# A change to a kernel

A Trainium2 kernel in raw Bass. Each change is traced through the code before it is run; then its result is given, and at the end why.

## The inputs

From the reference program:

~~~python
kernel_name = 'mk_decoder_preln_d2_seqx_r8_6d664f'
~~~

The reference program's inputs, by name, type and shape:

~~~text
x: float32 [2, 512, 128]
ctx_768: float32 [2, 77, 96]
L0_attn_cons_vec: float32 [16]
L0_attn_Wq: float32 [128, 128]
L0_attn_bq: float32 [128]
L0_attn_Wk: float32 [128, 128]
L0_attn_bk: float32 [128]
L0_attn_Wv: float32 [128, 128]
L0_attn_bv: float32 [128]
L0_attn_cg_W: float32 [128, 16]
L0_attn_cg_b: float32 [16]
L0_attn_am_W: float32 [16, 16]
L0_attn_am_b: float32 [16]
L0_attn_ca_Win: float32 [128, 384]
L0_attn_ca_bin: float32 [384]
L0_attn_ca_Wout: float32 [128, 128]
L0_attn_ca_bout: float32 [128]
L0_attn_mc_Win: float32 [128, 384]
L0_attn_mc_bin: float32 [384]
L0_attn_mc_Wout: float32 [128, 128]
L0_attn_mc_bout: float32 [128]
L0_attn_Wo: float32 [128, 128]
L0_attn_bo: float32 [128]
L0_xattn_Wq: float32 [128, 128]
L0_xattn_bq: float32 [128]
L0_xattn_Wk: float32 [96, 128]
L0_xattn_bk: float32 [128]
L0_xattn_Wv: float32 [96, 128]
L0_xattn_bv: float32 [128]
L0_xattn_Wo: float32 [128, 128]
L0_xattn_bo: float32 [128]
L0_ffn_centroids: float32 [8, 128]
L0_ffn_routing_bias: float32 [8]
L0_ffn_Wfc_r: float32 [8, 512, 128]
L0_ffn_Wproj_r: float32 [8, 128, 512]
L0_ffn_Wfc_sh: float32 [2, 512, 128]
L0_ffn_Wproj_sh: float32 [2, 128, 512]
L1_attn_qkv_w: float32 [384, 128]
L1_attn_qkv_b: float32 [384]
L1_attn_proj_w: float32 [128, 128]
L1_attn_proj_b: float32 [128]
L1_xattn_Wq: float32 [128, 128]
L1_xattn_bq: float32 [128]
L1_xattn_Wk: float32 [96, 128]
L1_xattn_bk: float32 [128]
L1_xattn_Wv: float32 [96, 128]
L1_xattn_bv: float32 [128]
L1_xattn_W1: float32 [128, 256]
L1_xattn_b1: float32 [256]
L1_xattn_W2: float32 [256, 128]
L1_xattn_b2: float32 [128]
L1_ffn_Wg: float32 [16, 128]
L1_ffn_W1: float32 [16, 128, 128]
L1_ffn_W2: float32 [16, 64, 128]
L1_ffn_Ws1: float32 [128, 256]
L1_ffn_Ws2: float32 [128, 128]
~~~

## The kernel

This version passes the check below. Parts that the changes do not touch are left out, as marked.

~~~python
from contextlib import ExitStack
import numpy as np
import concourse.bass as bass
from concourse import mybir
F32 = mybir.dt.float32
BF16 = mybir.dt.bfloat16
F32R = mybir.dt.float32r
ALU = mybir.AluOpType
ACT = mybir.ActivationFunctionType
AX = mybir.AxisListType
P = 128
D = 128
NB, S = 2, 512
# ... lines 14 to 23 left out
class Sems:
    def __init__(self, nc, ctx):
        self.nc, self.ctx, self.made = nc, ctx, {}
# ... lines 27 to 32 left out
class Chain:
    def __init__(self, eng, sem):
        self.eng, self.sem, self.n = eng, sem, 0
# ... lines 36 to 39 left out
class LayerNorm:
    def __init__(self, K, tag, banks=(0, 1)):
        self.K, self.tag, self.banks = K, tag, banks
        self.stats_done = K.sem(f"{tag}_stats_done")
        self.aggr_done = K.sem(f"{tag}_aggr_done")
        self.std_ready = K.sem(f"{tag}_std_ready")
        self.rstd_ready = K.sem(f"{tag}_rstd_ready")
        self.xn_ready = K.sem(f"{tag}_xn_ready")
        self.turned = K.sem(f"{tag}_turned")
        self.h_ready = K.sem(f"{tag}_h_ready")
        self.h_by_dve = K.sem(f"{tag}_h_by_dve")
    def table(self, act):
        K, nc = self.K, self.K.nc
        nc.scalar.activation(K.warm[:, :], K.eps[:, :], ACT.Sqrt)
    def stats(self, dve, b):
        K, nc = self.K, self.K.nc
# ... lines 56 to 61 left out
        K, nc = self.K, self.K.nc
# ... lines 63 to 70 left out
        K, nc = self.K, self.K.nc
# ... lines 72 to 78 left out
        K, nc = self.K, self.K.nc
# ... lines 80 to 83 left out
    def evacuate(self, act, b, bank=None):
        K, nc = self.K, self.K.nc
        bank = self.banks[b] if bank is None else bank
# ... lines 87 to 92 left out
    def turn(self, pe, b, bank=None):
        K, nc = self.K, self.K.nc
        bank = self.banks[b] if bank is None else bank
# ... lines 96 to 107 left out
class Job:
    stride = None
    def __init__(self, q, k, v, rows, heads, hd, b, key_tiles, q0, k0, out, scale, width, mparts, after=()):
        self.q, self.k, self.v, self.rows = q, k, v, rows
        self.heads, self.hd, self.b, self.key_tiles, self.q0, self.k0 = heads, hd, b, key_tiles, q0, k0
        self.out, self.scale, self.width, self.mparts = out, scale, width, mparts
        self.after = after
        self.after_v = self.after_b = ()
        self.G = len(heads)
        self.keys = sum(n for _, n in key_tiles)
        self.stride = self.stride or self.keys
        if self.keys > 512 // self.G:
            self.a_blocks = [([qt], [[j], [j + 1]]) for j in range(0, self.G, 2) for qt in range(TPB)]
        else:
            self.a_blocks = [([qt, qt + 1], [list(range(self.G))] * 2) for qt in range(0, TPB, 2)]
        self.units = [(kt, j) for kt in range(len(key_tiles)) for j in range(self.G)]
# ... lines 124 to 129 left out
    def max_rows(self, part):
        row, h0 = self.rows + part, self.heads[0]
        return self.by_tile(self.q[row:row + 1, h0:h0 + self.G, :].rearrange("r h t -> r (h t)"))
# ... lines 133 to 137 left out
class PairJob(Job):
    SIDE, STEP, PARTS = 64, 8, 6
    def columns(self, heads, tile, mx):
        pair = heads[0][0] // 2
        return mx[:, tile, pair:self.G:self.G // 2]
# ... lines 143 to 148 left out
    def max_rows(self, part):
        pair = self.heads[0] // 2
        return self.by_tile(self.q[self.PARTS + self.STEP * part::self.SIDE, pair:pair + self.G // 2, :]
                            .rearrange("r h t -> r (h t)"))
class CrossJob(Job):
# ... lines 154 to 161 left out
    def products(self, heads, q0):
        g = self.heads[0] // 4
        return [(0, self.G * CTX_PAD, self.q[:, g, q0:q0 + P], self.k[:, g, :, self.k0:self.k0 + CTX_PAD])]
class StripJob(Job):
    def __init__(self, q, k, v, strip, b, out, scale, mparts, first=0, count=4):
        super().__init__(q, k, v, 32, list(range(4 * strip + first, 4 * strip + first + count)), 8, b, KEY_TILES, b * S,
                         b * S, out, scale, 32, mparts)
        self.strip, self.first = strip, first
# ... lines 170 to 175 left out
    def max_rows(self, part):
        row = 32 * self.first + 8 * (3 - self.strip) + part
        return self.by_tile(self.q[row:row + 32 * (self.G - 1) + 1:32, self.strip, self.q0:self.q0 + S])
class Attention:
# ... lines 180 to 184 left out
    A_BANK, B_BANK, O_BANK = 0, 4, 7
    def __init__(self, K, tag, jobs, lead, lead_blocks, probs, osb, negmax, prologue=(), extras=None, held=(), evacuate_on_vector=False,
                 busy=(0, 0, 7), within=0):
        self.evacuate_on_vector, self.within = evacuate_on_vector, within
        self.K, self.jobs, self.lead, self.lead_blocks = K, jobs, lead, lead_blocks
# ... lines 190 to 203 left out
        for u, job in enumerate(jobs):
            self.landed_at.append(32 + (self.landed_at[u - lead - 1] if u > lead else 0))
# ... lines 206 to 208 left out
        for u, job in enumerate(jobs):
# ... lines 210 to 212 left out
            for i, (kt, j) in enumerate(job.units):
                self.unit_at[u, i] = g
                g += 1
                if j == job.G - 1:
                    self.group_end.append((g - 1, u, kt))
# ... lines 218 to 220 left out
        extras = extras or {}
        self.order = list(prologue)
        self._schedule(extras, held)
        self.order = [x for step in self.order for x in (step, *extras.get(("after", step), []))]
        self._keep_busy(*busy)
        self.free_at, self.count, self.bank_of, uses = {}, {}, {}, []
        for step in self.order:
            read = self.read_when(step)
            if read:
# ... lines 230 to 232 left out
                uses.append(read)
# ... lines 234 to 239 left out
        return self.counted(self.misc_read) if step[0] in "MT" else None
    def _schedule(self, extras, held):
        order, jobs = self.order, self.jobs
        todo, late = list(self.group_end), []
        g = 0
        def flush(upto, jobs_to=len(jobs)):
            for at, step in [x for x in late if x[0] <= upto]:
                order.append(step)
                late.remove((at, step))
            while todo and todo[0][0] <= upto - self.V_LAG and todo[0][1] < jobs_to:
                _, u, kt = todo.pop(0)
                order.append(("V", u, kt))
                if kt == len(jobs[u].key_tiles) - 1:
                    order.append(("E", u, 0))
                    late.append((upto + self.T_LAG, ("T", u, 0)))
        starts = [0, *held, len(jobs)]
        for first, end in zip(starts, starts[1:]):
# ... lines 257 to 265 left out
            for n, (u, i) in enumerate(units):
# ... lines 267 to 269 left out
                while issued < wanted:
                    v, at = blocks[issued]
                    order.append(("A", v, at))
# ... lines 273 to 281 left out
                if u in whole:
                    order.append(("M", u, 0))
                    whole = []
                order.append(("B", u, i))
# ... lines 286 to 292 left out
    def _keep_busy(self, first, each, bank):
        order, count, ramp = [], first, first > 0
        for step in self.order:
            ramp = (ramp or step[0] == "K") and step[0] != "V"
            if step[0] == "A" and ramp:
                order += [("K", count, bank)] if count else []
                count = each
            order.append(step)
        self.order = order
    def mx(self, u):
        G = self.jobs[u].G
        return self.max_columns(u).rearrange("p (j t) -> p t j", j=G)
    def max_columns(self, u):
        return self.negmax[:, u % (self.lead + 1), 0:TPB * self.jobs[u].G]
    def slot_free(self, pe, step):
        before = self.free_at[step][0]
# ... lines 309 to 312 left out
    def extra_tensor(self, pe, step):
        pass
# ... lines 315 to 320 left out
    def tensor(self, pe):
        K, nc, ps = self.K, self.K.nc, self.K.ps
        for step in self.order:
            kind, u, i = step
            if kind == "K":
                keep_busy(K, i, u)
                continue
            if kind not in "AMBVET":
                self.extra_tensor(pe, step)
                continue
            job = self.jobs[u]
            if kind == "A":
                tiles, heads = job.a_blocks[i]
                n = self.a_at[u, i]
                if i == 0:
                    for s, value in job.after:
                        pe.wait_ge(s, value)
                self.slot_free(pe, step)
                keep_busy(K, self.bank_of[step], self.within)
# ... lines 340 to 346 left out
            elif kind == "M":
                pe.wait_ge(self.a_max_done, self.a_at[u, len(job.a_blocks) - 1] + 1)
                self.slot_free(pe, step)
                nc.tensor.transpose(ps[0:TPB * job.G, self.bank_of[step], 0:P], self.max_columns(u), K.ident[:, :]) \
# ... lines 351 to 365 left out
            elif kind == "V":
# ... lines 367 to 374 left out
                for j in range(job.G):
                    slot = g[j] % self.P_SLOTS
                    last = nc.tensor.matmul(
                        ps[job.width * j:job.width * (j + 1), self.O_BANK, :],
# ... lines 379 to 381 left out
            elif kind == "T":
                pe.wait_ge(self.o_evacuated, u + 1)
                self.slot_free(pe, step)
                rows = job.G * job.width
# ... lines 386 to 389 left out
    def vector(self, dve):
        nc, ps = self.K.nc, self.K.ps
        turned = 0
        for step in self.order:
# ... lines 394 to 398 left out
            if kind == "A":
# ... lines 400 to 408 left out
                else:
                    scores = scores.rearrange("p b (j k) -> p b j k", k=job.stride)[:, :, :, 0:job.keys]
                    maxima = self.mx(u)[:, tiles[0]:tiles[1] + 1, 0:job.G]
# ... lines 412 to 414 left out
            elif kind == "M":
                dve.wait_ge(self.m_first_part, u + 1)
                part = job.mparts[0:TPB * job.G, u % (self.lead + 1), :, :]
                first = part[:, 0, :] if part.dtype == BF16 else as_f32(part[:, 0, :])
                nc.vector.tensor_tensor(part[:, 1, :], ps[0:TPB * job.G, self.bank_of[step], 0:P], first, ALU.subtract) \
                    .then_inc(self.misc_read, 1)
            elif kind == "E" and self.evacuate_on_vector:
# ... lines 422 to 424 left out
                rows = job.G * job.width
                nc.vector.tensor_copy(self.osb[0:rows, u % 2, :], ps[0:rows, self.O_BANK, :])                     .then_inc(self.o_evacuated, 1)
            elif kind == "T":
# ... lines 428 to 430 left out
                hd, G, w = job.hd, job.G, job.width
                tile = ps[:, self.bank_of[step], 0:TPB * G * w].rearrange("p (t j w) -> p t j w", t=TPB, w=w)
                inv = self.K.inv[:, 0:TPB * G].rearrange("p (t j) -> p t j", t=TPB)
# ... lines 434 to 438 left out
                out = job.out[:, t0:t0 + TPB, h0 * hd:(h0 + G) * hd].rearrange("p t (j d) -> p t j d", d=hd)
                nc.vector.tensor_tensor(out, tile[:, :, :, 0:hd], inv.unsqueeze(3).broadcast_to([P, TPB, G, hd]),
                                        ALU.mult).then_inc(self.misc_read, 1)
    def scalar(self, act):
        nc, ps = self.K.nc, self.K.ps
        for step in self.order:
# ... lines 445 to 457 left out
                nc.scalar.activation(self.probs[0:size, g % self.P_SLOTS, :],
                                     ps[0:size, self.B_BANK + g % self.B_SLOTS, :],
                                     ACT.Exp, scale=scale).then_inc(self.probs_ready, 1)
            elif kind == "M":
                slot = u % (self.lead + 1)
                act.wait_ge(self.m_turned, u + 1)
                if u > self.lead:
                    act.wait_ge(self.m_landed[slot], self.landed_at[u - self.lead - 1])
                nc.scalar.copy(job.mparts[0:TPB * job.G, slot, 0, :], ps[0:TPB * job.G, self.bank_of[step], 0:P]) \
                    .then_inc(self.m_first_part, 1)
            elif kind == "E" and not self.evacuate_on_vector:
                act.wait_ge(self.pv_done, self.pv_at[u, len(job.key_tiles) - 1] + 1)
                if u >= 2:
                    act.wait_ge(self.o_turned, u - 1)
                rows = job.G * job.width
                nc.scalar.copy(self.osb[0:rows, u % 2, :], ps[0:rows, self.O_BANK, :]).then_inc(self.o_evacuated, 1)
    def sync(self, sp):
        for step in self.order:
            kind, u, i = step
            if kind not in "AMBVET":
                self.extra_sync(sp, step)
                continue
            if kind != "M":
                continue
            job = self.jobs[u]
            slot = u % (self.lead + 1)
            sp.wait_ge(self.misc_read, self.m_count(u))
            for part in range(2):
                dst, src = job.max_rows(part), job.mparts[0:TPB * job.G, slot, part, :]
                if src.dtype == F32R:
                    dst, src = as_f32(dst), as_f32(src)
                sp.dma_start(dst, src).then_inc(self.m_landed[slot], 16)
class Stacks:
    def __init__(self, K, tag, items, slots, bufs, bank):
        self.K, self.items, self.slots, self.bank = K, items, slots, bank
        self.full, self.rest, self.parts = bufs
        self.projected = K.sem(f"{tag}_projected")
        self.gate_done = K.sem(f"{tag}_gate_done")
        self.f_by_act = K.sem(f"{tag}_f_by_act")
        self.f_by_dve = K.sem(f"{tag}_f_by_dve")
        self.part1_done = K.sem(f"{tag}_part1_done")
        self.rest_done = K.sem(f"{tag}_rest_done")
        self.part2_done = K.sem(f"{tag}_part2_done")
        self.part3_done = K.sem(f"{tag}_part3_done")
        self.v_done = K.sem(f"{tag}_v_done")
        self.cut = [n for n, it in enumerate(items) if it["kind"] in "qk"]
        self.stacked = [K.sem(f"{tag}_stacked{i}") for i in range(len(self.cut))]
    def number(self, n, test):
        return sum(bool(test(it)) for it in self.items[:n + 1])
    def _m(self, n):
        return self.cut.index(n)
    def read_when(self, n):
        it = self.items[n]
        if it["kind"] == "v":
            return self.v_done, self.number(n, lambda x: x["kind"] == "v")
        if it["kind"] == "gate":
            return self.gate_done, self.number(n, lambda x: x["kind"] == "gate")
        if it.get("gated"):
            return self.f_by_dve, self.number(n, lambda x: x.get("gated"))
        return self.part1_done, self._m(n) + 1
    def stacked_when(self, n):
        parts = self.items[n]["parts"]
        return self.stacked[self._m(n)], 16 * parts * (parts + 1) // 2
    def v_when(self, n):
# ... lines 522 to 533 left out
        K, nc, it = self.K, self.K.nc, self.items[n]
        bank = self.bank(n)
# ... lines 536 to 544 left out
        K, nc, it = self.K, self.K.nc, self.items[n]
# ... lines 546 to 572 left out
        K, nc, it = self.K, self.K.nc, self.items[n]
        bank = self.bank(n)
# ... lines 575 to 620 left out
    def loads(self, n):
# ... lines 622 to 628 left out
        for size in range(count, 0, -1):
            for part in range(size):
                at = row + hd * (part if it["kind"] == "q" else size - 1 - part)
                places.append((part, it["stack"][at:at + hd, :, it["s0"]:it["s0"] + it["cols"]]))
# ... lines 633 to 666 left out
class Region:
    SIZE = 49152
    def __init__(self, sb):
        self.sb, self.users = sb, 0
# ... lines 671 to 685 left out
def attention_buffers(sb, tag, where):
    return (sb("probs_" + tag, [P, Attention.P_SLOTS, 512], F32, where), sb("osb_" + tag, [P, 2, 512], F32, where),
            sb("negmax_" + tag, [P, 5, TPB * 4], F32, where))
# ... lines 689 to 692 left out
def keep_busy(K, bank, count):
    for _ in range(count):
        K.nc.tensor.matmul(K.ps[:, bank, 3 * P:4 * P], K.squares[:, 0, :], K.squares[:, 1, :], start=True, stop=True,
                           skip_group_check=True)
def turn_tiles(nc, pe, K, src, bank0, ready, sem, first=0, count=NT):
# ... lines 698 to 712 left out
def decoder_kernel(nc, A, out):
    ctx = ExitStack()
    with ctx:
        K = Kernel()
        K.nc = nc
        K.sem = Sems(nc, ctx)
        def sb(name, shape, dt=F32, where=ctx):
            return where.enter_context(nc.sbuf_tensor(name, shape, dt))
        K.ps = ctx.enter_context(nc.psum_tensor("ps", [P, 8, 512], F32))
        K.x_tok = sb("x_tok", [P, NT, D])
        K.h_ft = sb("h_ft", [P, NB * S])
        K.xn = sb("xn", [P, NT, D])
        K.stats = sb("stats", [P, NT, 6])
        K.mv = sb("mv", [P, NT, 2])
        K.std = sb("std", [P, 2, NT])
        K.eps = sb("eps", [P, 1])
        K.warm = sb("warm", [P, 1])
        K.ident = sb("ident", [P, P])
        K.inv = sb("inv", [P, 64])
        K.by_strip = sb("columns_by_strip", [P, len(COLUMNS)])
        K.gate = sb("gate", [P, HALF])
# ... lines 734 to 742 left out
        K.squares = squares_sb
# ... lines 744 to 790 left out
        Q = QuantTiles(K, sb)
        X = CrossTiles(K, sb, W, row, y_ft)
        with ExitStack() as st:
            experts_gelu(K, sb, st, W, A, routing_b, wfc, wproj, h2, ffn0_loaded, nc, Q, X, weights, columns_sb, wide, ft_a, col, row,
                         (w1, w2, ws1, ws2, xw1, xw2), rest_loaded, first_sems)
        experts_sems = sorted(set(K.sem.made) - set(keep))
        with ExitStack() as st:
            outputs = quantised_attention(K, sb, st, row, Q, tok_a, ft_a, nc, quant_tiles, experts_sems)
        hid, up2, h2_last = silu_tiles
        tail = HeadsTail(K, sb, col, row, tok_a, ft_a, xw1, xw2, cross_tiles[0], h2_last, up2, (w1, ws1), rest_loaded,
                         W["L1_ffn_Wg"])
        ready = SiluConstants(K, sb)
        with ExitStack() as st:
            cross_attention_heads(K, sb, st, W, X, tok_a, nc, cross_tiles[1:], tail, ready, outputs)
        with ExitStack() as st:
            experts_silu(K, sb, st, W, w2, ws2, out, nc, Q, hid, tail, ready)
CAUSAL_W = 0.7
META_W = (0.9 - 0.8) / 0.2 * 0.3
class GatedAttention(Attention):
    lead_growth = 4
    FILL_BANK = 6
    def __init__(self, K, stk, stk_prologue, bufs, jobs, lead, prologue, extras, held, W, col, row, wide):
        self.wide = wide
        self.own_bank = {wide.TURN: 4, wide.Q: 5, wide.SCORES: 7}
        self.stk, self.stk_prologue, self.W, self.col, self.row = stk, stk_prologue, W, col, row
        self.tok_a, self.tok_b, self.ft_a, self.c_ft = bufs[3:]
        self.mix_read_act = K.sem("mix_read_act")
        self.mix_read_dve = K.sem("mix_read_dve")
        self.mix_ready = K.sem("mix_ready")
        self.mix_step = K.sem("mix_step")
# ... lines 821 to 827 stand in the diff
        for s in self.mixes:
            steps += (s[0], s[2]) in (("C", 1), ("D", 1))
            self.step_at[s] = steps
    def read_when(self, step):
        kind, u, i = step
        if kind == "P" and u >= self.stk_prologue:
            return self.stk.read_when(u)
        if kind in "CD":
            return self.counted(self.mix_read_act if i == 0 else self.mix_read_dve)
        if kind == "X":
            return None if i in self.own_bank else self.wide.freed(u, i)
        return super().read_when(step)
    def read(self, step):
        return self.free_at[step][1]
    def last_turned(self, eng, b, meta):
        u = max(n for n, j in enumerate(self.jobs) if j.b == b and j.meta == meta)
        eng.wait_ge(*self.free_at["T", u, 0][1])
    def extra_tensor(self, pe, step):
        K, nc, ps, bank = self.K, self.K.nc, self.K.ps, self.bank_of.get(step)
        kind, b, i = step
        if kind == "P":
            if b >= self.stk_prologue:
                self.slot_free(pe, step)
            if b == self.stk_prologue:
                pe.wait_ge(*self.late_loaded)
            if b == 7:
                self.ln.wait_half(pe, 1)
            if self.stk.items[b].get("meta") is not None:
                pe.wait_ge(self.c_ready, self.stk.items[b]["meta"] + 1)
            self.stk.pe_project(pe, b)
            if b == self.stk_prologue - 1:
                self.ln.turn(pe, 1)
        if kind == "W":
            pe.wait_ge(*self.read(("D", b, 0)))
            nc.tensor.matmul(ps[:, self.FILL_BANK, :], self.W["L0_attn_mc_Wout"][:, :],
                             self.ft_a[:, b * S:(b + 1) * S], start=True, stop=True).then_inc(self.wide.n["meta_done"], 1)
        if kind == "X":
            if bank is not None:
                self.slot_free(pe, step)
            self.wide.tensor(pe, b, i, self.own_bank.get(i, bank))
        if kind not in "CD":
            return
        half = slice(b * S, (b + 1) * S)
        self.slot_free(pe, step)
        if i == 0 or (kind, i) == ("C", 2):
            self.last_turned(pe, b, kind == "D")
            src = self.tok_b if i == 0 else self.tok_a
            for t in range(TPB):
                last = nc.tensor.transpose(ps[:, bank, t * P:(t + 1) * P], src[:, b * TPB + t, :], K.ident[:, :])
        elif i == 1:
            pe.wait_ge(*self.read((kind, b, 0)))
            w = self.W["L0_attn_ca_Wout" if kind == "C" else "L0_attn_mc_Wout"]
            last = nc.tensor.matmul(ps[:, bank, :], w[:, :], self.ft_a[:, half], start=True, stop=True)
        else:
            pe.wait_ge(self.c_ready, NB + b + 1)
            for t in range(TPB):
                last = nc.tensor.matmul(ps[:, bank, t * P:(t + 1) * P],
                                        self.ft_a[:, b * S + t * P:b * S + (t + 1) * P],
                                        self.W["L0_attn_Wo"][:, :], start=True, stop=True, skip_group_check=True)
        last.then_inc(self.mix_ready, 1)
    def extra_scalar(self, act, step):
        kind, b, i = step
        if kind == "P":
            self.stk.act_first(act, b)
# ... lines 892 to 906 left out
        elif kind in "CD" and i == 0:
# ... lines 908 to 913 left out
        K, nc = self.K, self.K.nc
        kind, b, i = step
# ... lines 916 to 921 left out
        if kind not in "CD" or i == 0:
# ... lines 923 to 952 left out
        K, nc, stk = self.K, self.K.nc, self.stk
# ... lines 954 to 966 left out
        kind, n, _ = step
# ... lines 968 to 972 left out
def gated_attention(K, sb, st, A, W, col, row, packed, tok_a, ft_a, w_ident, x_loaded, w_loaded, gated_tiles, wide, wfc, wproj,
# ... lines 974 to 989 left out
    def q_or_k(kind, w, b, stack, hd, parts, h=None, **more):
        weights, bias = W["L0_attn_" + w][:, :], "L0_attn_" + w.replace("W", "b")
        items.append(dict(kind=kind, w=weights, sides=PAIR_SIDES if parts == 3 else 1,
                          bias=(col_at if parts == 3 else col)[bias], h=h or K.h_ft, t0=b * S, cols=S, s0=0,
                          stack=stack[:, b, :, :], hd=hd, parts=parts, **more))
    def v_of(w, b, v, hd, h=None, **more):
        items.append(dict(kind="v", w=W["L0_attn_" + w][:, :], bias=row["L0_attn_" + w.replace("W", "b")],
# ... lines 997 to 999 left out
    for b in range(NB):
        q_or_k("k", "Wk", b, k16, 8, 3, step=8, filled=(made_k, 1))
        items.append(dict(kind="gate", w=W["L0_attn_cg_W"][:, :], bias=gate_bias[:, :], h=K.h_ft, t0=b * S,
# ... lines 1003 to 1012 left out
    PROLOGUE, PROLOGUE_CUTS = 4, 2
    stk = Stacks(K, "stk0", items, 2, stack_buffers(sb, "0", 2, st),
                 lambda n: 2 + n if n < PROLOGUE else att.bank_of["P", n, 0])
    def jobs_of(kind, b, first):
# ... lines 1017 to 1021 left out
        for g, count in groups:
# ... lines 1023 to 1030 left out
            out.append(job)
        return out
    jobs = []
# ... lines 1034 to 1038 left out
    def item_steps(first, n, at, extras, gap=2):
        for i in range(n):
            extras.setdefault(2 * (at + gap * i), []).append(("P", first + i, 0))
            extras.setdefault(2 * (at + gap * i + 1), []).append(("Q", first + i, 0))
            extras.setdefault(2 * (at + gap * i + 2), []).append(("R", first + i, 0))
    extras = {}
    item_steps(4, 3, 1, extras)
    item_steps(7, 4, 12, extras)
    item_steps(11, 3, 40, extras)
    for i in range(3):
        extras.setdefault(2 * (46 + i), []).append(("C", 0, i))
    item_steps(14, 3, 50, extras)
    for at, step in ((168, ("C", 1, 0)), (170, ("C", 1, 1)), (172, ("C", 1, 2)), (174, ("P", 17, 0)),
                     (175, ("P", 18, 0))):
        extras.setdefault(at, []).append(step)
    held = 15
    extras["held", held] = [("Q", 17, 0), ("Q", 18, 0), ("R", 17, 0), ("R", 18, 0), ("P", 19, 0)] + [("D", 0, 0), ("D", 0, 1), ("D", 0, 2), ("K", 8, 7)]
    extras["end"] = [("D", 1, 0)]
    prologue = [("P", n, 0) for n in range(PROLOGUE)]
    last_gated = max(u for u, j in enumerate(jobs) if j.out is tok_a)
    extras["after", ("E", last_gated, 0)] = [("F", last_gated, 0), ("F", last_gated, 1)]
    X = WideCross
    extras.setdefault(100, []).append(("X", 0, X.KV))
    extras["held", held] += [("X", 0, X.NORM)]
    extras["after", ("A", held, 1)] = [("X", 0, X.TURN)]
    extras["after", ("A", held, 3)] = [("X", 0, X.Q)]
    extras["after", ("A", held + 1, 1)] = [("X", 0, X.SCORES)]
    extras["after", ("M", held + 1, 0)] = [("K", 4, 3)]
    for at, step in ((178, X.PROBS), (182, X.VALUES), (186, X.OUT), (191, X.STATS2)):
        extras.setdefault(at, []).append(("X", 0, step))
    extras["after", ("E", len(jobs) - 1, 0)] = [("X", 0, X.TURN2)]
    extras["after", ("T", len(jobs) - 1, 0)] = [("X", 0, X.LOW), ("X", 0, X.RAW)]
    extras["end"] += [("K", 4, 7), ("W", 1, 0), ("K", 6, 7), ("X", 0, X.FIRST)]
    prologue[2:2] = [("Q", 0, 0)]
    prologue += [("Q", 2, 0), ("L", 0, 0), ("L", 2, 0)]
    bufs = (*attention_buffers(sb, "0", st), tok_a, tok_b, ft_a, c_ft)
    att = GatedAttention(K, stk, PROLOGUE, bufs, jobs, 2, prologue, extras, (held,), W, col, row, wide)
    def load_experts(act, i):
        tile, name = ((wfc, "L0_ffn_Wfc"), (wproj, "L0_ffn_Wproj"))[i]
        act.dma_start(tile[:, :, :], A[name]).then_inc(ffn0_loaded, 16)
    att.load_experts = load_experts
    att.experts_loaded = ffn0_loaded
    ln = LayerNorm(K, "ln0")
    x_second = K.sem("x_second")
    gate_ready, gate_sum = K.sem("gate_ready"), K.sem("gate_sum")
    late_loaded = K.sem("late_loaded")
    att.ln = ln
    jobs[0].after = [*jobs[0].after, (ln.h_by_dve, 1)]
    att.cleared = (made_v, 5)
    att.late_loaded = (late_loaded, 16 * (len(packed) - 3))
    FIRST_BUSY = 22
    squares = packed[0][0]
    x_tiles = A["x"].rearrange("b (t p) d -> p (b t) d", p=P)
    def whole(tile):
        return tile[:, :] if len(tile.shape) == 2 else tile[:, :, :]
    with nc.Block() as block:
        @block.sync
        def _(sp):
            sp.dma_start(K.x_tok[:, 0:TPB, :], x_tiles[:, 0:TPB, :]).then_inc(x_loaded, 16)
            sp.dma_start(squares[:, 0:FIRST_SQUARES, :], A["squares"][:, 0:FIRST_SQUARES, :]).then_inc(w_loaded, 16)
            for tile, name in packed[1:4]:
                src = A[name] if tile.shape[0] == A[name].shape[0] else A[name].broadcast_to(list(tile.shape))
                sp.dma_start(whole(tile), src).then_inc(w_loaded, 16)
            sp.dma_start(squares[:, FIRST_SQUARES:, :], A["squares"][:, FIRST_SQUARES:, :]).then_inc(late_loaded, 16)
            for tile, name in packed[4:]:
                src = A[name] if tile.shape[0] == A[name].shape[0] else A[name].broadcast_to(list(tile.shape))
                sp.dma_start(whole(tile), src).then_inc(late_loaded, 16)
            att.sync(sp)
        @block.scalar
        def _(act):
# ... lines 1109 to 1116 left out
            att.scalar(act)
# ... lines 1118 to 1135 left out
        def _(pe):
            pe.wait_ge(w_ident, 3)
            for _ in range(FIRST_BUSY):
                nc.tensor.matmul(K.ps[:, att.FILL_BANK, 3 * P:4 * P], K.ident[:, :], K.ident[:, :], start=True, stop=True,
# ... lines 1140 to 1147 left out
            keep_busy(K, att.FILL_BANK, 4)
            ln.wait_half(pe, 0)
            att.tensor(pe)
        @block.vector
        def _(dve):
# ... lines 1153 to 1164 left out
            att.vector(dve)
def attention_block(nc, att):
    with nc.Block() as block:
        @block.sync
        def _(sp):
            att.sync(sp)
        @block.scalar
        def _(act):
            att.scalar(act)
        @block.tensor
        def _(pe):
            att.tensor(pe)
        @block.vector
        def _(dve):
            att.vector(dve)
# ... lines 1180 to 1190 left out
class WideCross:
# ... lines 1192 to 1194 left out
    def __init__(self, K, sb, W, col, row, y_ft, tok_a, ft_a, h2, wfc, routing_b):
        self.wfc, self.routing_b = wfc, routing_b
        self.first = sb("first_expert", [P, 2, 512], F32R)
        self.raw, self.biased = sb("raw", [P, NT, self.EXPERTS]), sb("biased", [P, NT, self.EXPERTS])
        self.K, self.W, self.col, self.row, self.y_ft = K, W, col, row, y_ft
        self.tok_a, self.ft_a, self.h2 = tok_a, ft_a, h2
        self.k = sb("k_all", [P, NB * CTX_LEN])
        self.v = sb("v_all", [CTX_LEN, NB, D])
        self.red = sb("red_all", [P, 3, NT])
        self.ln, self.ln2 = LayerNorm(K, "ln1"), LayerNorm(K, "ln2")
        self.n = {x: K.sem("x0_" + x) for x in (
            "kv_done", "k_out", "v_out", "q_done", "q_out", "s_done", "max_done", "shifted", "exp_done", "sum_done",
            "inverted", "normed", "turned", "p_out", "o_done", "o_out", "bias_added", "y_done", "added", "h_high",
            "h_low", "residual", "raw_done", "raw_out", "biased", "w_high", "w_low", "meta_done")}
# ... lines 1209 to 1221 left out
        K, nc, n, W = self.K, self.K.nc, self.n, self.W
# ... lines 1223 to 1273 left out
        K, nc, n = self.K, self.K.nc, self.n
# ... lines 1275 to 1304 left out
        K, nc, n, red = self.K, self.K.nc, self.n, self.red
# ... lines 1306 to 1390 left out
class QuantTiles:
    BANK = (2, 4, 6)
    def __init__(self, K, sb):
        self.v = sb("v_q", [P, NB, TPB, 16, 32])
        self.wT = sb("wqT", [P, 4, D])
        self.bias = sb("qkv_bias", [1, 3, D])
        self.ones_row = sb("ones_row", [1, 512])
        self.ones = sb("ones_rows", [6, P])
        self.round = sb("plus_round", [P, 1])
        self.ends = sb("x_ends", [P, 2, NB])
        self.strip = sb("strip_rows", [P, 2, 4, 4])
        self.picked = sb("strip_picked", [P, 2, 4])
        self.bounds = sb("strip_bounds", [P, 2, 2, 4])
        self.ident = sb("ident_bf16", [P, P], BF16)
# ... lines 1405 to 1441 left out
class CrossTiles:
    def __init__(self, K, sb, W, row, y_ft):
        keys = NB * CTX_LEN
        self.K, self.W, self.row, self.y_ft = K, W, row, y_ft
        self.q = sb("qs_x", [P, 4, NB * S], F32R)
        self.k = sb("ks_x", [P, 4, 4, NB * CTX_PAD], F32R)
        self.v = sb("v_x", [P, NB, 1, 16, 32])
        self.full = sb("full_kx", [P, keys])
        self.parts = sb("parts_kx", [P, 2, keys], F32R)
        self.n = {x: K.sem("kx_" + x) for x in ("made", "projected", "full", "first", "second", "v_out", "stacked")}
# ... lines 1452 to 1464 left out
        K, nc, keys = self.K, self.K.nc, NB * CTX_LEN
# ... lines 1466 to 1472 left out
        K, nc = self.K, self.K.nc
# ... lines 1474 to 1483 left out
        K, nc = self.K, self.K.nc
# ... lines 1485 to 1798 left out
class Ranges:
    NEG_MIN, MAX, SCALE, INV, LOW, HIGH = range(6)
    def __init__(self, nc, tile, w):
        self.nc, self.tile, self.w = nc, tile, w
# ... lines 1803 to 1819 left out
        neg_min, top, scale, inv, zero, high = (t[:, i, :] for i in range(6))
        chain(vec.tensor_tensor(scale, top, neg_min, ALU.add))
        chain(vec.tensor_scalar(scale, scale, 1.0 / QMAX, 1e-8, ALU.mult, ALU.max))
        chain(vec.reciprocal(inv, scale))
        chain(vec.tensor_tensor(zero, neg_min, inv, ALU.mult))
        chain(vec.tensor_scalar(zero, zero, ROUND, None, ALU.add))
        return vec.tensor_scalar(high, zero, -1.0, ROUND + QMAX, ALU.mult, ALU.add)
    def scaled(self, ops, dst, src, a=0):
        return ops.tensor_scalar(dst, src, self.column(self.INV, a), ROUND, ALU.mult, ALU.add)
    def ints(self, ops, dst, src, a=0):
        return ops.tensor_scalar(dst, src, ROUND, self.column(self.HIGH, a), ALU.subtract, ALU.min)
    def rounded(self, chain, dst, src, a=0):
        chain(self.nc.vector.tensor_scalar(dst, src, self.column(self.INV, a), ROUND, ALU.mult, ALU.add))
        return self.nc.vector.tensor_scalar(dst, dst, self.column(self.LOW, a), self.column(self.HIGH, a), ALU.max,
                                            ALU.min)
    def value(self, dst, src, a=0):
        return self.nc.vector.tensor_scalar(dst, src, ROUND, self.column(self.SCALE, a), ALU.subtract, ALU.mult)
class WeightQuant:
    COUNT, STEPS = 4, 12
    def __init__(self, K, sb, qkv_w, proj_w):
        self.K = K
        self.out = sb("weights_quantised", [P, self.COUNT, D])
        self.ranges = [Ranges(K.nc, sb(f"weight_range{a}", [P, 6, 1]), 1) for a in range(self.COUNT)]
        self.src = [qkv_w[:, 0, :], qkv_w[:, 1, :], qkv_w[:, 2, :], proj_w[:, :]]
    def quantise(self, chain, a):
        r, dst = self.ranges[a], self.out[:, a, :]
        chain(r.reduce(chain, self.src[a]))
        r.follow(chain)
        chain(r.rounded(chain, dst, self.src[a]))
# ... lines 1849 to 1854 stand in the diff
        self.reduced = K.sem(f"{tag}_reduced")
        self.turned = K.sem(f"{tag}_turned")
        self.diagonal = K.sem(f"{tag}_diagonal")
        self.spread = K.sem(f"{tag}_spread")
    def tensor(self, pe, ends):
        K, nc, n = self.K, self.K.nc, self.n
        pe.wait_ge(self.reduced, 1)
        nc.tensor.transpose(K.ps[0:n, self.bank, 0:P], ends, K.ident[:, :]).then_inc(self.turned, 1)
        pe.wait_ge(self.diagonal, 1)
        nc.tensor.matmul(K.ps[:, self.bank, P:P + n], self.ones[0:n, :], self.tops[0:n, 1:1 + n], start=True,
                         stop=True, skip_group_check=True).then_inc(self.spread, 1)
    def vector(self, dve, chain):
        K, nc, n = self.K, self.K.nc, self.n
        dve.wait_ge(self.turned, 1)
        chain(nc.vector.tensor_reduce(self.tops[0:n, 0:1], K.ps[0:n, self.bank, 0:P], AX.X, ALU.max))
        nc.vector.tensor_scalar(self.tops[0:n, 1:1 + n], K.ident[0:n, 0:n], self.tops[0:n, 0:1], None, ALU.mult) \
            .then_inc(self.diagonal, 1)
        dve.wait_ge(self.spread, 1)
        return K.ps[:, self.bank, P:P + n]
class QuantOutputs:
    def __init__(self, K, row, Q, tok_a, ft_a, o_ints, out_range, spread_out, n, chain, tokens_done):
        self.K, self.row, self.Q, self.tok_a, self.ft_a, self.o_ints = K, row, Q, tok_a, ft_a, o_ints
        self.range, self.spread, self.n, self.chain, self.tokens_done = out_range, spread_out, n, chain, tokens_done
    def spread_range(self, pe):
        self.spread.tensor(pe, self.range.tile[:, 0:2, :].rearrange("p e a -> p (e a)"))
    def turn(self, pe, b):
        K, n = self.K, self.n
        pe.wait_ge(n["o_ints"], b + 1)
        for i in range(TPB):
# ... lines 1884 to 1886 left out
        K, n = self.K, self.n
# ... lines 1888 to 1899 left out
        K, nc, n, chain = self.K, self.K.nc, self.n, self.chain
# ... lines 1901 to 1917 left out
        K, n = self.K, self.n
# ... lines 1919 to 1921 left out
        K.nc.vector.scalar_tensor_tensor(out=tiles, in0=K.ps[:, 2 + b, :].rearrange("p (t d) -> p t d", d=D),
                                         scalar=self.range.column(Ranges.SCALE), in1=tiles, op0=ALU.mult,
                                         op1=ALU.add).then_inc(n["added"], 1)
        dve.wait_ge(n["added"], b + 1)
def quantised_attention(K, sb, st, row, Q, tok_a, ft_a, nc, tiles_of_region, done_sems):
    T = NB * S
    q, k, t, ints, x_scaled, xq, w_high, w_low, w_v, o_ints = tiles_of_region
    out_range = Ranges(nc, sb("out_range", [P, 6, 1], F32), 1)
    tops = sb("tops", [6, 7], F32)
    x_range = Ranges(nc, sb("x_range", [P, 6, 1], F32, st), 1)
    qkv_range = Ranges(nc, sb("qkv_range", [P, 6, 3], F32, st), 3)
    score_scale = sb("score_scale", [P, 1], F32, st)
    half_ends = sb("half_ends", [P, 2, 3, NB], F32, st)
    mparts = sb("mparts_q", [TPB * 4, 3, 2, P], BF16, st)
    n = {x: K.sem("q1_" + x) for x in ("x_scale", "x_quant", "w_high", "w_low", "w_v", "q_done", "k_done", "v_done",
                                       "reduced", "ranges", "q_scaled", "k_scaled", "v_scaled", "k_first", "q_ints0", "k_ints0", "q_ints1", "k_ints1",
                                       "v_ints", "v_ready", "first_strip", "strips", "score_scale", "o_scaled",
                                       "o_ints", "o_turned", "o_out0", "o_out1", "bias_added", "y_done", "added")}
    spread_qkv = Spread(K, "q1_qkv", 0, 3, tops, Q.ones)
    spread_out = Spread(K, "q1_out", 0, 1, tops, Q.ones)
    BANK = Q.BANK
    def half(b):
        return slice(b * S, (b + 1) * S)
    jobs = []
    for b in range(NB):
        for g in range(4):
            for first, count in [(0, 2), (2, 2)] if g == b == 0 else [(0, 4)]:
                jobs.append(StripJob(q, k, Q.v, g, b, tok_a, score_scale, mparts, first, count))
    jobs[0].after = [(n["first_strip"], 2), (n["q_scaled"], 2)]
    for u in range(2, len(jobs)):
        jobs[u].after = [(n["strips"], 2 * (u - 1))]
# ... lines 1953 to 1960 stand in the diff
    K.sem.release(done_sems)
    def strip_of(ops, which, g, b):
        return ops.tensor_scalar((q, k)[which][:, g, half(b)], ints[:, which, half(b)], Q.low(which, g),
                                 Q.high(which, g), ALU.max, ALU.min)
    def ends_by_half(dve, a, done):
        for b in range(NB):
            dve.wait_ge(done, b + 1)
            product = K.ps[:, BANK[a] + b, :]
            chain(nc.vector.tensor_reduce(half_ends[:, 0, a, b:b + 1], product, AX.X, ALU.min, negate=True))
            chain(nc.vector.tensor_reduce(half_ends[:, 1, a, b:b + 1], product, AX.X, ALU.max))
    with nc.Block() as block:
        @block.tensor
        def _(pe):
            Q.bias_of_values(K, 1)
            pe.wait_ge(n["w_high"], 1)
            for a in range(2):
                for b in range(NB):
                    pe.wait_ge(n["x_quant"], b + 1)
                    nc.tensor.matmul(K.ps[:, BANK[a] + b, :], w_high[:, a, :], xq[:, half(b)], start=False, stop=False,
                                     skip_group_check=True)
                    pe.wait_ge(n["w_low"], 1)
                    nc.tensor.matmul(K.ps[:, BANK[a] + b, :], w_low[:, a, :], xq[:, half(b)], start=False, stop=True,
                                     skip_group_check=True).then_inc((n["q_done"], n["k_done"])[a], 1)
            pe.wait_ge(n["w_v"], 1)
            for b in range(NB):
                for i in range(TPB):
                    tokens = slice(b * S + i * P, b * S + (i + 1) * P)
                    last = nc.tensor.matmul(K.ps[:, BANK[2] + b, i * P:(i + 1) * P], as_f32(xq[:, tokens]), w_v[:, :],
                                            start=False, stop=True, skip_group_check=True)
                last.then_inc(n["v_done"], 1)
            spread_qkv.tensor(pe, qkv_range.tile[:, 0:2, :].rearrange("p e a -> p (e a)"))
            att.tensor(pe)
        @block.scalar
        def _(act):
# ... lines 1995 to 1999 left out
            for a, b in ((0, 0), (0, 1), (1, 1), (2, 0), (2, 1)):
                nc.scalar.activation(t[:, a, half(b)], K.ps[:, BANK[a] + b, :], ACT.Identity, bias=Q.round[:, :],
                                     scale=qkv_range.column(Ranges.INV, a)) \
                    .then_inc((n["q_scaled"], n["k_scaled"], n["v_scaled"])[a], 1)
            nc.scalar.activation(K.warm[:, :], K.eps[:, :], ACT.Exp)
            act.wait_ge(n["score_scale"], 1)
            att.scalar(act)
        @block.vector
        def _(dve):
# ... lines 2009 to 2043 left out
            att.vector(dve)
        @block.gpsimd
        def _(pool):
            def values(b):
                pool.wait_ge(n["v_scaled"], b + 1)
# ... lines 2049 to 2071 left out
        def _(sp):
            att.sync(sp)
    return outputs
class HeadsTail:
    TURN, UP_A, UP_B, DOWN, STATS, TURN_H, LOW, RAW = range(8)
    EXPERTS, SPLITS = 16, 9
    def __init__(self, K, sb, col, row, tok_a, ft_a, xw1, xw2, relu, h2, up2, raw_up, rest_loaded, centroids):
        self.centroids = centroids
        self.prob, self.red = sb("prob1", [P, NT, self.EXPERTS]), sb("red1", [P, 3, NT])
        self.K, self.col, self.row, self.tok_a, self.ft_a = K, col, row, tok_a, ft_a
        self.xw1, self.xw2, self.relu, self.h2, self.up2, self.raw_up = xw1, xw2, relu, h2, up2, raw_up
        self.rest_loaded = rest_loaded
        self.ln = LayerNorm(K, "ln5")
        self.n = {x: K.sem("x2_" + x) for x in ("o_turned", "o_out", "up_done", "up_out", "bias_added", "y_done",
                                                "added", "h_high", "h_low", "w_high", "w_low", "raw_done",
                                                "max_done", "shifted", "exp_done")}
# ... lines 2088 to 2104 left out
        K, nc, n = self.K, self.K.nc, self.n
# ... lines 2106 to 2136 left out
        K, nc, n = self.K, self.K.nc, self.n
# ... lines 2138 to 2156 left out
        K, nc, n = self.K, self.K.nc, self.n
# ... lines 2158 to 2186 left out
class HeadsAttention(Attention):
    def __init__(self, tail, *given, **named):
        self.tail = tail
        super().__init__(*given, **named)
    def read_when(self, step):
        kind, b, i = step
        return self.tail.freed(b, i) if kind == "Y" else super().read_when(step)
    def extra_tensor(self, pe, step):
        kind, b, i = step
        if kind == "Y":
            if i == self.tail.TURN:
                last_job = max(u for u, job in enumerate(self.jobs) if job.b == b)
                pe.wait_ge(*self.free_at["T", last_job, 0][1])
            if step in self.bank_of:
                self.slot_free(pe, step)
            self.tail.tensor(pe, b, i, self.bank_of.get(step))
    def extra_scalar(self, act, step):
        kind, b, i = step
# ... lines 2205 to 2211 left out
        kind, b, i = step
# ... lines 2213 to 2216 left out
def cross_attention_heads(K, sb, st, W, X, tok_a, nc, tiles_of_region, tail, ready, outputs):
# ... lines 2218 to 2223 left out
    jobs = [CrossJob(X.q, X.k, X.v, 32, list(range(g, g + 4)), 8, b, [(0, NK)], b * S, b * CTX_PAD, tok_a, 8.0 ** -0.5,
                     32, mparts) for b in range(NB) for g in (0, 4, 8, 12)]
    for b in range(NB):
        jobs[4 * b].after = [(s["stacked"][b], 48)]
    extras = {at: [("Y", 0, step)] for at, step in ((24, tail.TURN), (25, tail.UP_A), (26, tail.UP_B), (28, tail.DOWN))}
    for k in range(tail.SPLITS):
        extras.setdefault(5 + 2 * k, []).append(("W", k, 0))
    extras["after", ("E", len(jobs) - 2, 0)] = [("Y", 0, tail.STATS)]
    extras["after", ("E", len(jobs) - 1, 0)] = [("Y", 0, tail.TURN_H)]
    extras["end"] = [("Y", 0, tail.RAW), ("Y", 0, tail.LOW), ("K", 8, 7)]
    att = HeadsAttention(tail, K, "attx", jobs, 4, 6, *attention_buffers(sb, "x", st), extras=extras, busy=(3, 2, 7))
# ... lines 2235 to 2247 left out
    with nc.Block() as block:
        @block.sync
        def _(sp):
            load(sp, 0, (0, 2))
            load(sp, 1, (0, 1, 2))
            att.sync(sp)
        @block.tensor
        def _(pe):
            outputs.spread_range(pe)
            keep_busy(K, 6, 6)
            for b in range(NB):
                outputs.turn(pe, b)
            keep_busy(K, 6, 1)
            for b in range(NB):
                outputs.project(pe, b)
            keep_busy(K, 6, 6)
# ... lines 2264 to 2268 left out
            att.tensor(pe)
        @block.scalar
        def _(act):
# ... lines 2272 to 2284 left out
            att.scalar(act)
# ... lines 2286 to 2289 left out
        def _(dve):
# ... lines 2291 to 2302 left out
            att.vector(dve)
class SiluConstants:
    E, NP_, PARTS = 16, 8, 72
    def __init__(self, K, sb):
        self.K = K
        self.parts = sb("comb1_parts", [P, NT, self.PARTS], BF16)
        self.pick = sb("pick1", [self.PARTS, self.NP_, 2, 64], BF16)
        self.keys = sb("tmp1", [P, NT, self.E])
        self.made, self.padded = K.sem("f1_made"), K.sem("f1_padded")
        self.run, self.chain, self.number = top2(K.nc, K.nc.vector, K, lambda *a: sb(*a[:-1]), None, "f1", self.E, self.keys[:, :, :])
# ... lines 2313 to 2505 left out
    A = {"x": I["x"], "ctx_768": np.transpose(I["ctx_768"], (2, 0, 1)).reshape(CTX_D, NB * CTX_LEN)}
# ... lines 2507 to 2583 left out
~~~

## The check

Each version is built for the chip and then run in the instruction-level simulator with its race detector on. The run must end, and the outputs must be finite and agree with the reference within bounds. A version can fail by a data race, a semaphore race, a deadlock, NaN or inf, wrong values, a read of memory that it has not written, or a refusal by the build. The simulator fills memory that was never written with NaN and refuses most reads of bytes that still belong to an earlier tile. The race detector takes semaphore waits and drains, with what follows from them, as order. Queue order serves between TensorE's matmuls and transposes, except in the row-tile case below; on another engine it does not order a compute instruction's write after an earlier compute instruction's read, whatever the distance. It also counts as data races, when nothing orders them, two engines on one PSUM bank and 32-partition quadrant, reads included; two matmuls from different row tiles of one tiling mode into one bank and quadrant; and two Pool instructions in which different Q7 cores both read or both write the same 16 partitions, the cores being counted from each operand's start partition. A wait on an engine's compute instruction covers its earlier compute instructions. Most reads of SBUF or PSUM bytes last written under another tensor's name are refused, padding included.

## Change 1, to the kernel above

~~~diff
--- before.py
+++ after.py
@@ -821,7 +821,7 @@
         self.c_ready = K.sem("c_ready")
         self.bias_added = K.sem("bias_added")
         super().__init__(K, "att0", jobs, lead, 8, *bufs[:3], prologue=prologue, extras=extras, held=held,
-                         busy=(0, 1, self.FILL_BANK))
+                         busy=(20, 2, self.FILL_BANK))
         self.mixes = [s for s in self.order if s[0] in "CD"]
         self.mix_at = {s: n + 1 for n, s in enumerate(self.mixes)}
         steps, self.step_at = 0, {}
@@ -1849,6 +1849,13 @@
         chain(r.value(dst, dst))
 class QuantAttention(Attention):
     lead_growth = 4
+    def __init__(self, values_read, *given, **named):
+        self.values_read = values_read
+        super().__init__(*given, **named)
+    def extra_tensor(self, pe, step):
+        if step[0] == "G":
+            pe.wait_ge(*self.values_read)
+            keep_busy(self.K, self.O_BANK, step[1])
 class Spread:
     def __init__(self, K, tag, bank, w, tops, ones):
         self.K, self.bank, self.n, self.tops, self.ones = K, bank, 2 * w, tops, ones
@@ -1953,8 +1960,11 @@
     jobs[0].after_b = [(n["k_first"], 1), (n["k_scaled"], 1), (n["v_scaled"], 2)]
     for b in range(NB):
         jobs[5 * b].after_v = [(n["v_ready"], b + 1)]
-    att = QuantAttention(K, "attq", jobs, 2, 8, *attention_buffers(sb, "q", st), evacuate_on_vector=True,
-                         extras={g: [("K", 1, 1)] for g in range(105, 128, 2)}, busy=(0, 0, 1))
+    ramp = [("A", 0, 2), ("A", 0, 3)] + [("A", 1, i) for i in range(4)] + [("A", 2, i) for i in range(3)]
+    extras = {("after", step): [("G", 2, 0)] for step in ramp}
+    att = QuantAttention((n["v_scaled"], 2), K, "attq", jobs, 2, 8, *attention_buffers(sb, "q", st), evacuate_on_vector=True,
+                         extras={**extras, **{g: [("K", 1, 1)] for g in range(105, 128, 2)}},
+                         busy=(10, 0, 1))
     chain = Chain(nc.vector, K.sem("q1_chain"))
     outputs = QuantOutputs(K, row, Q, tok_a, ft_a, o_ints, out_range, spread_out, n, chain,
                            att.free_at["T", len(jobs) - 1, 0][1])
~~~

### Trace

1. Hunks in order.
 - Hunk 1: `GatedAttention` passes `busy=(20, 2, self.FILL_BANK)` instead of `(0, 1, ...)`. It touches filler matmuls in PSUM bank 6, columns 384:512, all 128 partitions.
 - Hunk 2: `QuantAttention` gains `__init__` and `extra_tensor`. Step "G" waits on `values_read` and then fills `O_BANK` (7).
 - Hunk 3: nine "A" steps of jobs 0 to 2 each get a following `("G", 2, 0)`. `busy` becomes `(10, 0, 1)`, and the semaphore is `(n["v_scaled"], 2)`.

2. Hunk 3, the ten fills in bank 1. `_keep_busy(10, 0, 1)` starts with `ramp = first > 0`, so the first "A" is preceded by `("K", 10, 1)`, and `count` then becomes 0. Could an engine still read bank 1? The block's products use `BANK = (2, 4, 6)` plus b, so banks 2 to 7, and `spread_qkv` uses bank 0. No printed line of this block puts bank 1 in use earlier. The following "A" write is on TensorE too, and the skill page on PSUM says matmuls land in issue order. The operand `K.squares` is the one that existing fills read. Nothing is found here.

3. Hunk 2, who last read bank 7? The value product for b=1 sits in `BANK[2] + 1 = 7`.
 - DVE reads it in `ends_by_half`. PE passes `pe.wait_ge(self.reduced, 1)` in `spread_qkv.tensor` before `att.tensor`.
 - ACT reads it in the loop's final pair `(2, 1)`, which gives the second `v_scaled` increment. "G" waits for 2.
 The ACT read is closed by `pe.wait_ge(*self.values_read)`.

4. Can that wait hang? ACT issues all five activations before `att.scalar(act)`, and the printed part of that loop waits on no attention step. Its leading waits are left out. `jobs[0].after_b` already names `(n["v_scaled"], 2)`, which suggests that the value is reachable. Only ACT is seen incrementing it. The tuple `("G", 2, 0)` unpacks as three fields, and `step[1]` is 2 fills. The constructor takes the pair first and K second, matching the call.

5. Does a "G" come after the first "V", which accumulates in bank 7? Jobs 0 and 1 have G=2. With four key tiles and 512 keys, 512 > 256 gives 4 A blocks each. Job 2 has G=4 and 8 blocks. `lead_blocks` is 8, so A(0,*) and A(1,*) form the lead, and A(2,0) to A(2,2) belong to the growth. The first "V" needs `todo[0][0] = 1 <= upto - V_LAG`. `V_LAG` and the `wanted` formula are left out, so this stays open. The list stopping at three is consistent with the first "V" following A(2,2), but does not prove it.

6. Hunk 1, first trip. `ramp` is now true from the start, where it used to be false until the first "K" step of the order, `("K", 8, 7)` at `held`. The first "A" gets 20 fills in bank 6, and each later "A" gets 2 until the first "V". The prologue projects into banks 2 + n, so 2 to 5; the layer norm uses banks (0, 1); the earlier fillers already use bank 6. The twenty fills and those of the 8 lead blocks are quiet, as no "B" has run.

7. Middle trip: is bank 6 a score slot of "B"? ACT reads `ps[0:size, self.B_BANK + g % self.B_SLOTS, :]` with `B_BANK` 4. `B_SLOTS` is left out. Banks 4 to 6 lie between `B_BANK` and `O_BANK`. The quant block's `after_b` requires the two key readers (banks 4, 5) and `v_scaled` 2 (banks 6, 7), which fits three slots. On that reading g=2 is written to bank 6 and read by `ACT.Exp`.

8. Does the earlier version already prove such fills safe? Its ramp ran only from `held` = 15. Counting units: P17 and P18 are placed at 174 and 175, before `held`, and STATS2 at 191, with `held + 1` the last job that the extras name. Jobs of 16 and 8 units that total 192 leave 16 units after 176, which suggests two G=2 jobs with 4 A blocks each. That is 8 blocks; if the lead of that segment is also 8, every "A" of that segment would precede its first "B", and no fill falls between a "B" and an "A". The old fills therefore say little about this case.

9. In the first segment the situation differs: after the lead, growth blocks such as A(2,0), A(2,1), A(2,2) are issued while B units run, before the first "V". Each is now preceded by `("K", 2, 6)`. In `tensor`, `keep_busy(K, i, u)` runs and `continue`s with no wait, and `slot_free` for the "A" comes after it and guards the A banks only. If B unit 2 precedes such an "A", the fill writes bank 6, all four quadrants, while ACT may still be exponentiating it. That is unordered PE against ACT in one bank and quadrant, and the fill also overwrites columns 384:512.

10. Could an implied order save it? The next "B" wait on bank 6 comes only at g=5. The "A" wait comes only after its fill, so it does not order that fill. No printed wait orders the fill after `probs_ready` for unit 2. The remaining doubt is whether a growth "A" really sits between B2 and the first "V"; growth blocks before "V" (step 5) make it likely, though the formula is unseen.

11. Weighing: the quant fills have their wait, `pe.wait_ge(*self.values_read)`. The gated fills in bank 6 have none and now reach a segment where score units probably share that bank. The forecast is a data race between filler matmuls and the Exp read of bank 6, ahead of any wrong value. A pass remains quite possible if the unseen `B_SLOTS` is 2 or the growth blocks precede B2.

Verdict before the run: it fails with a data race (chance of passing: 45 in 100).

### Result

The version failed with a data race.

~~~text
PsumBankConflict: PSUM bank conflict (core 0): PE WRITE(ps) and the earlier Activation READ(ps) both use PSUM bank 6, partitions 0-31, and nothing orders them: the earlier instruction is Activation instruction #23 and engine PE is only synchronized with Activation instructions through #19.
Prior Instruction I-255 : ACT Activation wait:S[att0_b_scores_ready]>=3 out=[dt.float32@probs_0_set+1024:[[5120, 128], [1, 512]]] in=[dt.float32@ps_set+3072:[[4096, 128], [1, 512]], 0, 0.3535533905932738, 0] func=ActivationFunctionType.Exp  update:S[att0_probs_ready]++1
Current Instruction I-1195 :  PE Matmult out=[dt.float32@ps_set+3456:[[4096, 128], [1, 128]]] in=[dt.float32@square_weights_set+128:[[2048, 128], [1, 128]], dt.float32@square_weights_set:[[2048, 128], [1, 128]]] start_tensor_calc=True stop_tensor_calc=True tile_size=(128, 128) tile_position=(0, 0) 
~~~

## Trying a fix

Step 9 found it: the PE write I-1195 in bank 6 is a growth block's filler from `busy=(20, 2, self.FILL_BANK)`, the Activation read I-255 (#23) the Exp of unit 2, and PE is synchronized only through #19. Between first "B" and first "V", fillers need the idle `O_BANK`.

~~~diff
--- before.py
+++ after.py
@@ -292,9 +292,11 @@
         order += extras.get("end", [])
     def _keep_busy(self, first, each, bank):
-        order, count, ramp = [], first, first > 0
+        order, count, ramp, seen = [], first, first > 0, set()
         for step in self.order:
             ramp = (ramp or step[0] == "K") and step[0] != "V"
+            seen.add(step[0])
+            at = self.O_BANK if "B" in seen and "V" not in seen else bank
             if step[0] == "A" and ramp:
-                order += [("K", count, bank)] if count else []
+                order += [("K", count, at)] if count else []
                 count = each
             order.append(step)
~~~

After the first "B" the opening fillers leave the score banks and use bank 7, as the cross-attention fillers do; the first "V" ends them and returns the later ones, before an "A" from `held` on, to bank 6, before `X.SCORES` takes bank 7. No count changes. The risks are an unseen early reader of bank 7, the extra filler at `held`, and a quant "G" that follows the first "V", which this fault would have hidden. A pass is more likely than not. Chance of passing: 75 in 100.

The patched version passed the check.

The patched version passes, which confirms that the opening fillers were at fault. It was not run on a chip. The patch cures the fault: between the first "B" and the first "V" they leave the score banks, with no wait added and every filler kept. The fillers need not go to `O_BANK`: a wait that covers the Exp read would also have ordered them. Those at `held` still use bank 6. "Growth block's filler" and "idle" rest on left-out lines, though bank 7 passed. The extra filler at `held` and the quant fills also passed, none tested alone.

## Why change 1 failed

The deciding rule is in the check and in the Trainium skill's PSUM page: a TensorE write and a ScalarE read of one bank and quadrant must be ordered. Before the change, `busy=(0, 1, ...)` kept `ramp` false until `("K", 8, 7)` at `held`. That page measures such collisions returning error 1004 and wrong reads, so a chip run could go wrong where the two overlap in time.

The trace in hindsight. Step 9 decided it, with the lack of an implied order that step 10 expected; both hold.

The result settles step 7's doubt: bank 6 is a score slot, so with `B_BANK` 4 and `O_BANK` 7 three slots are the likely count, and step 11's escape of `B_SLOTS` being 2 is gone. It also settles that a fill follows the third score unit without a covering wait.

Steps 5, 7 and 9 leaned on left-out lines (`wanted`, `V_LAG`, `B_SLOTS`). Step 8 was a guess at job sizes from extras positions, and neither run confirms it. The pass of the patched version agrees with steps 3 and 5 on the quant fills.

To carry over. When filler matmuls with no wait are enabled in a new stretch of a schedule, list which other engine may still read or write that PSUM bank and quadrant there, including score slots formed by a base plus a modulus, and find the order that covers the access.
